# A change to a kernel

A Trainium2 kernel in raw Bass. Each change is traced through the code before it is run; then its result is given, and at the end why.

## The reference

~~~python
import numpy as np
import jax
import jax.numpy as jnp
def _softmax(x, axis=-1):
    return jax.nn.softmax(x, axis=axis)
def _gelu(x):
    return jax.nn.gelu(x, approximate=True)
def _silu(x):
    return jax.nn.silu(x)
def _sigmoid(x):
    return jax.nn.sigmoid(x)
def _layernorm(x, axis=-1, eps=1e-05):
    m = jnp.mean(x, axis=axis, keepdims=True)
    v = jnp.var(x, axis=axis, keepdims=True)
    return (x - m) / jnp.sqrt(v + eps)
def _scatter_add(tgt, idx, src, axis=0):
    return tgt.at[idx].add(src)
def _segment_sum(src, seg, n):
    return jax.ops.segment_sum(src, seg, n)
kernel_name = 'mk_rec_standalone_d1_rec_r8_48ca29'
def setup_inputs(seed: int=0):
    np.random.seed(seed)
    _w = jnp.asarray
    def _rec_inputs():
        import jax
        import jax.numpy as jnp
        _rk = jax.random.key(seed)
        r_inputs = 0.000470451 + 0.999764 * jax.random.normal(jax.random.fold_in(_rk, 1), (2048, 32, 64), jnp.float32)
        return r_inputs
    r_inputs = _rec_inputs()
    def _L0_rec_setup():
        import jax, jax.numpy as jnp
        import numpy as np
        NUM_FIELDS = 32
        EMB_DIM = 64
        BATCH = 1024
        key = jax.random.key(seed)
        inputs = jax.random.normal(key, (BATCH, NUM_FIELDS, EMB_DIM), dtype=jnp.float32)
        return {'inputs': inputs}
    _L0_rec_all = _L0_rec_setup()
    _L0_rec_in = {k: v for k, v in _L0_rec_all.items() if k in ()}
    del _L0_rec_all
    return {'r_inputs': r_inputs}
def reference(r_inputs):
    import jax
    import jax.numpy as jnp
    def _L0_rec_ref(inputs):
        import jax, jax.numpy as jnp
        import numpy as np
        NUM_FIELDS = 32
        EMB_DIM = 64
        BATCH = 1024
        F, D = (NUM_FIELDS, EMB_DIM)
        x = inputs.reshape(-1, F, D)
        B = x.shape[0]
        xt = jnp.transpose(x, (0, 2, 1))
        had = jnp.einsum('bhd,bmd->bhmd', xt, xt)
        had = had.reshape(B, F, D, D)
        iu, ju = jnp.triu_indices(D, k=1)
        V = had[:, :, iu, ju]
        return V.reshape(B, -1)
    y = _L0_rec_ref(r_inputs)
    return y
_drawn_inputs = setup_inputs
def setup_inputs(seed=0):
    import zlib
    import numpy as np
    out = dict(_drawn_inputs(seed))
    spreads = {}
    factors = {}
    for name, (base, spread) in spreads.items():
        noise = np.random.default_rng([zlib.crc32(name.encode()), seed]).standard_normal(out[name].shape)
        drawn = base * np.exp(spread * noise) if base else spread * noise
        out[name] = jnp.asarray(drawn.astype(out[name].dtype))
    for name, factor in factors.items():
        out[name] = (out[name] * factor).astype(out[name].dtype)
    return out
~~~

## The kernel

This version passes the check below.

~~~python
from contextlib import ExitStack
import concourse.bass as bass
from concourse import mybir
F32 = mybir.dt.float32
MULT = mybir.AluOpType.mult
P = 128
SLOTS = 2
BUFFERS = 2
HALVES = 2
GROUP = 8
PAD = 8
FIRST_GROUPS = (2, 2, 4, 8, 8, 8)
def row_order(D):
    upper = [(0, 1)] + [(i, 2) for i in range(1, D - 1, 2)] + [(D - 1, 1)]
    lower = [(i, 2) for i in range(D, 2 * D - 2, 2)] + [(2 * D - 2, 1)]
    order = []
    for n in range(max(len(upper), len(lower))):
        order += upper[n:n + 1] + lower[n:n + 1]
    return order
def build(nc: bass.Bass, x_dram: bass.AP, out_dram: bass.AP):
    batch, D, H = x_dram.shape
    F = H // 2
    ROWS = H - 1
    row_starts = [i * (H - 1) - i * (i - 1) // 2 for i in range(ROWS + 1)]
    PAIRS = row_starts[-1]
    TILES = batch // P
    W = 3 * D
    assert F == D and out_dram.shape[1] == F * PAIRS
    first_plan, f = [], 0
    for k in FIRST_GROUPS:
        first_plan.append((f, f + k))
        f += k
    plan = [(f, f + GROUP) for f in range(0, F, GROUP)]
    assert first_plan[-1][1] == F
    UNITS, FIRST_UNITS = len(plan), len(first_plan)
    order = row_order(D)
    assert sum(m for _, m in order) == ROWS
    STEPS = len(order)
    def first_unit(t):
        return 0 if t == 0 else FIRST_UNITS + (t - 1) * UNITS
    x_tiles = x_dram.rearrange("(t p) d h -> t p (d h)", p=P)
    out_tiles = out_dram.rearrange("(t p) n -> t p n", p=P)
    COPIES = 2 * HALVES
    with ExitStack() as ctx:
        x_rows = [ctx.enter_context(nc.sbuf_tensor(f"x_row{s}", [P, D * H], F32)) for s in range(SLOTS)]
        expanded = [ctx.enter_context(nc.sbuf_tensor(f"expanded{s}", [P, F * W + PAD], F32))
                    for s in range(SLOTS)]
        products = [ctx.enter_context(nc.sbuf_tensor(f"products{b}", [P, GROUP * PAIRS], F32))
                    for b in range(BUFFERS)]
        pads_set = ctx.enter_context(nc.semaphore("pads_set"))
        x_loaded = [ctx.enter_context(nc.semaphore(f"x_loaded{s}")) for s in range(SLOTS)]
        tile_expanded = ctx.enter_context(nc.semaphore("tile_expanded"))
        rows_computed = ctx.enter_context(nc.semaphore("rows_computed"))
        unit_stored = [ctx.enter_context(nc.semaphore(f"unit_stored{b}")) for b in range(BUFFERS)]
        block = ctx.enter_context(nc.Block())
        @block.gpsimd
        def _(pool):
            for s in range(SLOTS):
                nc.gpsimd.memset(expanded[s][:, F * W:F * W + PAD], 0.0).then_inc(pads_set, 1)
        @block.scalar
        def _(act):
            def load(t, slot):
                act.dma_start(x_rows[slot][:, :], x_tiles[t]).then_inc(x_loaded[slot], 16)
            def expand(slot):
                by_field = x_rows[slot][:, :].rearrange("p (d f two) -> p f two d", d=D, two=2)
                wide = expanded[slot][:, 0:F * W].rearrange("p (f w) -> p f w", w=W)
                for half in range(HALVES):
                    f0, f1 = half * F // HALVES, (half + 1) * F // HALVES
                    even, odd = by_field[:, f0:f1, 0, :], by_field[:, f0:f1, 1, :]
                    twice = wide[:, f0:f1, 0:2 * D].rearrange("p f (c d) -> p f c d", c=2)
                    nc.scalar.copy(twice, even.unsqueeze(2).broadcast_to([P, f1 - f0, 2, D])
                                   ).then_inc(tile_expanded, 1)
                    nc.scalar.copy(wide[:, f0:f1, 2 * D:3 * D], odd).then_inc(tile_expanded, 1)
            for t in range(SLOTS):
                load(t, t)
            for t in range(TILES):
                slot = t % SLOTS
                act.wait_ge(x_loaded[slot], 16 * (t // SLOTS + 1))
                if t >= SLOTS:
                    act.wait_ge(rows_computed, STEPS * first_unit(t - SLOTS + 1))
                expand(slot)
                if t + SLOTS < TILES:
                    act.wait_ge(tile_expanded, COPIES * (t + 1))
                    load(t + SLOTS, slot)
        @block.vector
        def _(dve):
            def multiply(slot, fields, buffer, i, m):
                f0, f1 = fields
                k, n = f1 - f0, ROWS - i
                odd = D if i >= D else 0
                pitch = products[buffer].shape[1]
                place = bass.AP(products[buffer], row_starts[i], [[pitch, P], [PAIRS, k], [n, m], [1, n]])
                pitch = expanded[slot].shape[1]
                first = bass.AP(expanded[slot], f0 * W + odd + i + 1, [[pitch, P], [W, k], [1, m], [1, n]])
                second = bass.AP(expanded[slot], (i % D) * W + D + i + 1,
                                 [[pitch, P], [0, k], [W + 1, m], [1, n]])
                return nc.vector.tensor_tensor(place, first, second, MULT)
            dve.wait_ge(pads_set, SLOTS)
            done = 0
            for t in range(TILES):
                for n, fields in enumerate(first_plan if t == 0 else plan):
                    c = first_unit(t) + n
                    if n == 0:
                        dve.wait_ge(tile_expanded, COPIES * (t + 1))
                    if c >= BUFFERS:
                        dve.wait_ge(unit_stored[c % BUFFERS], 16 * (c // BUFFERS))
                    for i, m in order:
                        if done > 1:
                            dve.wait_ge(rows_computed, done - 1)
                        multiply(t % SLOTS, fields, c % BUFFERS, i, m).then_inc(rows_computed, 1)
                        done += 1
        @block.sync
        def _(sp):
            def store(t, fields, buffer):
                f0, f1 = fields
                sp.dma_start(out_tiles[t][:, f0 * PAIRS:f1 * PAIRS],
                             products[buffer][:, 0:(f1 - f0) * PAIRS]).then_inc(unit_stored[buffer], 16)
            for t in range(TILES):
                for n, fields in enumerate(first_plan if t == 0 else plan):
                    c = first_unit(t) + n
                    sp.wait_ge(rows_computed, STEPS * (c + 1))
                    store(t, fields, c % BUFFERS)
            total = first_unit(TILES)
            for b in range(BUFFERS):
                sp.wait_ge(unit_stored[b], 16 * (total // BUFFERS))
def kernel(r_inputs):
    import numpy as np
    import concourse.bacc as bacc
    from concourse.bass_utils import run_bass_kernel_spmd
    x = np.ascontiguousarray(r_inputs)
    batch, fields, dim = x.shape
    nc = bacc.Bacc("TRN2", target_bir_lowering=False, num_devices=1)
    x_dram = nc.dram_tensor("x_dram", x.shape, mybir.dt.from_np(x.dtype), kind="ExternalInput").ap()
    out_dram = nc.dram_tensor("out_dram", (batch, fields * dim * (dim - 1) // 2), F32,
                              kind="ExternalOutput").ap()
    build(nc, x_dram, out_dram)
    result = run_bass_kernel_spmd(nc, [{"x_dram": x}], core_ids=[0])
    return result.results[0]["out_dram"]
~~~

## The check

Each version is built for the chip and then run in the instruction-level simulator with its race detector on. The run must end, and the outputs must be finite and agree with the reference within bounds. A version can fail by a data race, a semaphore race, a deadlock, NaN or inf, wrong values, a read of memory that it has not written, or a refusal by the build. The simulator fills memory that was never written with NaN and refuses most reads of bytes that still belong to an earlier tile.

## Change 1, to the kernel above

~~~diff
--- before.py
+++ after.py
@@ -6,17 +6,22 @@
 P = 128
 SLOTS = 2
 BUFFERS = 2
-HALVES = 2
 GROUP = 8
-PAD = 8
+PAD = 32
 FIRST_GROUPS = (2, 2, 4, 8, 8, 8)
-def row_order(D):
-    upper = [(0, 1)] + [(i, 2) for i in range(1, D - 1, 2)] + [(D - 1, 1)]
-    lower = [(i, 2) for i in range(D, 2 * D - 2, 2)] + [(2 * D - 2, 1)]
-    order = []
-    for n in range(max(len(upper), len(lower))):
-        order += upper[n:n + 1] + lower[n:n + 1]
-    return order
+def interleaved(*runs):
+    chains = []
+    for r0, r1 in runs:
+        chain = [(r0, 1)] if (r1 - r0) % 2 == 0 else []
+        chain += [(i, 2) for i in range(r0 + len(chain), r1 - 1, 2)] + [(r1 - 1, 1)]
+        chains.append(chain)
+    steps, last = [], {}
+    for n in range(max(len(chain) for chain in chains)):
+        for which, chain in enumerate(chains):
+            if n < len(chain):
+                steps.append((*chain[n], last.get(which)))
+                last[which] = len(steps) - 1
+    return steps
 def build(nc: bass.Bass, x_dram: bass.AP, out_dram: bass.AP):
     batch, D, H = x_dram.shape
     F = H // 2
@@ -24,7 +29,7 @@
     row_starts = [i * (H - 1) - i * (i - 1) // 2 for i in range(ROWS + 1)]
     PAIRS = row_starts[-1]
     TILES = batch // P
-    W = 3 * D
+    W = H - 1
     assert F == D and out_dram.shape[1] == F * PAIRS
     first_plan, f = [], 0
     for k in FIRST_GROUPS:
@@ -33,51 +38,55 @@
     plan = [(f, f + GROUP) for f in range(0, F, GROUP)]
     assert first_plan[-1][1] == F
     UNITS, FIRST_UNITS = len(plan), len(first_plan)
-    order = row_order(D)
-    assert sum(m for _, m in order) == ROWS
-    STEPS = len(order)
+    upper = interleaved((0, D // 2 + 1), (D // 2 + 1, D))
+    lower = interleaved((D, D + D // 2 + 1), (D + D // 2 + 1, ROWS))
     def first_unit(t):
         return 0 if t == 0 else FIRST_UNITS + (t - 1) * UNITS
     x_tiles = x_dram.rearrange("(t p) d h -> t p (d h)", p=P)
     out_tiles = out_dram.rearrange("(t p) n -> t p n", p=P)
-    COPIES = 2 * HALVES
+    COPIES = 3
     with ExitStack() as ctx:
         x_rows = [ctx.enter_context(nc.sbuf_tensor(f"x_row{s}", [P, D * H], F32)) for s in range(SLOTS)]
-        expanded = [ctx.enter_context(nc.sbuf_tensor(f"expanded{s}", [P, F * W + PAD], F32))
+        even_odd = [ctx.enter_context(nc.sbuf_tensor(f"even_odd{s}", [P, F * H + PAD], F32))
                     for s in range(SLOTS)]
+        even_twice = ctx.enter_context(nc.psum_tensor("even_twice", [P, SLOTS, F * W + PAD], F32))
         products = [ctx.enter_context(nc.sbuf_tensor(f"products{b}", [P, GROUP * PAIRS], F32))
                     for b in range(BUFFERS)]
-        pads_set = ctx.enter_context(nc.semaphore("pads_set"))
+        sbuf_pads_set = ctx.enter_context(nc.semaphore("sbuf_pads_set"))
+        psum_pads_set = ctx.enter_context(nc.semaphore("psum_pads_set"))
         x_loaded = [ctx.enter_context(nc.semaphore(f"x_loaded{s}")) for s in range(SLOTS)]
         tile_expanded = ctx.enter_context(nc.semaphore("tile_expanded"))
-        rows_computed = ctx.enter_context(nc.semaphore("rows_computed"))
+        upper_computed = ctx.enter_context(nc.semaphore("upper_computed"))
+        lower_computed = ctx.enter_context(nc.semaphore("lower_computed"))
         unit_stored = [ctx.enter_context(nc.semaphore(f"unit_stored{b}")) for b in range(BUFFERS)]
         block = ctx.enter_context(nc.Block())
-        @block.gpsimd
-        def _(pool):
-            for s in range(SLOTS):
-                nc.gpsimd.memset(expanded[s][:, F * W:F * W + PAD], 0.0).then_inc(pads_set, 1)
+        def place(buffer, k, i, m):
+            pitch = products[buffer].shape[1]
+            return bass.AP(products[buffer], row_starts[i], [[pitch, P], [PAIRS, k], [ROWS - i, m], [1, ROWS - i]])
+        def row_operand(slot, k, i, m):
+            pitch = even_odd[slot].shape[1]
+            return bass.AP(even_odd[slot], (i % D) * H + i + 1,
+                           [[pitch, P], [0, k], [H + 1, m], [1, ROWS - i]])
         @block.scalar
         def _(act):
             def load(t, slot):
                 act.dma_start(x_rows[slot][:, :], x_tiles[t]).then_inc(x_loaded[slot], 16)
             def expand(slot):
                 by_field = x_rows[slot][:, :].rearrange("p (d f two) -> p f two d", d=D, two=2)
-                wide = expanded[slot][:, 0:F * W].rearrange("p (f w) -> p f w", w=W)
-                for half in range(HALVES):
-                    f0, f1 = half * F // HALVES, (half + 1) * F // HALVES
-                    even, odd = by_field[:, f0:f1, 0, :], by_field[:, f0:f1, 1, :]
-                    twice = wide[:, f0:f1, 0:2 * D].rearrange("p f (c d) -> p f c d", c=2)
-                    nc.scalar.copy(twice, even.unsqueeze(2).broadcast_to([P, f1 - f0, 2, D])
-                                   ).then_inc(tile_expanded, 1)
-                    nc.scalar.copy(wide[:, f0:f1, 2 * D:3 * D], odd).then_inc(tile_expanded, 1)
+                even = by_field[:, :, 0, :]
+                both = even_odd[slot][:, 0:F * H].rearrange("p (f two d) -> p f two d", two=2, d=D)
+                twice = even_twice[:, slot, 0:F * W].rearrange("p (f w) -> p f w", w=W)
+                nc.scalar.copy(both, by_field).then_inc(tile_expanded, 1)
+                nc.scalar.copy(twice[:, :, 0:D - 1], even[:, :, 1:D]).then_inc(tile_expanded, 1)
+                nc.scalar.copy(twice[:, :, D - 1:W], even).then_inc(tile_expanded, 1)
             for t in range(SLOTS):
                 load(t, t)
             for t in range(TILES):
                 slot = t % SLOTS
                 act.wait_ge(x_loaded[slot], 16 * (t // SLOTS + 1))
                 if t >= SLOTS:
-                    act.wait_ge(rows_computed, STEPS * first_unit(t - SLOTS + 1))
+                    act.wait_ge(upper_computed, len(upper) * first_unit(t - SLOTS + 1))
+                    act.wait_ge(lower_computed, len(lower) * first_unit(t - SLOTS + 1))
                 expand(slot)
                 if t + SLOTS < TILES:
                     act.wait_ge(tile_expanded, COPIES * (t + 1))
@@ -85,18 +94,14 @@
         @block.vector
         def _(dve):
             def multiply(slot, fields, buffer, i, m):
-                f0, f1 = fields
-                k, n = f1 - f0, ROWS - i
-                odd = D if i >= D else 0
-                pitch = products[buffer].shape[1]
-                place = bass.AP(products[buffer], row_starts[i], [[pitch, P], [PAIRS, k], [n, m], [1, n]])
-                pitch = expanded[slot].shape[1]
-                first = bass.AP(expanded[slot], f0 * W + odd + i + 1, [[pitch, P], [W, k], [1, m], [1, n]])
-                second = bass.AP(expanded[slot], (i % D) * W + D + i + 1,
-                                 [[pitch, P], [0, k], [W + 1, m], [1, n]])
-                return nc.vector.tensor_tensor(place, first, second, MULT)
-            dve.wait_ge(pads_set, SLOTS)
-            done = 0
+                k = fields[1] - fields[0]
+                first = bass.AP(even_twice, slot * (F * W + PAD) + fields[0] * W + i,
+                                [[SLOTS * (F * W + PAD), P], [W, k], [1, m], [1, ROWS - i]])
+                return nc.vector.tensor_tensor(place(buffer, k, i, m), first, row_operand(slot, k, i, m), MULT)
+            for s in range(SLOTS):
+                nc.vector.memset(even_twice[:, s, F * W:F * W + PAD], 0.0).then_inc(psum_pads_set, 1)
+            dve.wait_ge(psum_pads_set, SLOTS)
+            dve.wait_ge(sbuf_pads_set, SLOTS)
             for t in range(TILES):
                 for n, fields in enumerate(first_plan if t == 0 else plan):
                     c = first_unit(t) + n
@@ -104,11 +109,34 @@
                         dve.wait_ge(tile_expanded, COPIES * (t + 1))
                     if c >= BUFFERS:
                         dve.wait_ge(unit_stored[c % BUFFERS], 16 * (c // BUFFERS))
-                    for i, m in order:
-                        if done > 1:
-                            dve.wait_ge(rows_computed, done - 1)
-                        multiply(t % SLOTS, fields, c % BUFFERS, i, m).then_inc(rows_computed, 1)
-                        done += 1
+                    for i, m, follows in upper:
+                        if follows is not None:
+                            dve.wait_ge(upper_computed, len(upper) * c + follows + 1)
+                        multiply(t % SLOTS, fields, c % BUFFERS, i, m).then_inc(upper_computed, 1)
+        @block.gpsimd
+        def _(pool):
+            def multiply(slot, fields, buffer, i, m):
+                k, r = fields[1] - fields[0], i - D
+                pitch = even_odd[slot].shape[1]
+                first = bass.AP(even_odd[slot], fields[0] * H + D + r + 1,
+                                [[pitch, P], [H, k], [1, m], [1, ROWS - i]])
+                second = bass.AP(even_odd[slot], r * H + D + r + 1,
+                                 [[pitch, P], [0, k], [H + 1, m], [1, ROWS - i]])
+                return nc.gpsimd.tensor_tensor(place(buffer, k, i, m), first, second, MULT)
+            for s in range(SLOTS):
+                nc.gpsimd.memset(even_odd[s][:, F * H:F * H + PAD], 0.0).then_inc(sbuf_pads_set, 1)
+            pool.wait_ge(sbuf_pads_set, SLOTS)
+            for t in range(TILES):
+                for n, fields in enumerate(first_plan if t == 0 else plan):
+                    c = first_unit(t) + n
+                    if n == 0:
+                        pool.wait_ge(tile_expanded, COPIES * t + 1)
+                    if c >= BUFFERS:
+                        pool.wait_ge(unit_stored[c % BUFFERS], 16 * (c // BUFFERS))
+                    for i, m, follows in lower:
+                        if follows is not None:
+                            pool.wait_ge(lower_computed, len(lower) * c + follows + 1)
+                        multiply(t % SLOTS, fields, c % BUFFERS, i, m).then_inc(lower_computed, 1)
         @block.sync
         def _(sp):
             def store(t, fields, buffer):
@@ -118,7 +146,8 @@
             for t in range(TILES):
                 for n, fields in enumerate(first_plan if t == 0 else plan):
                     c = first_unit(t) + n
-                    sp.wait_ge(rows_computed, STEPS * (c + 1))
+                    sp.wait_ge(upper_computed, len(upper) * (c + 1))
+                    sp.wait_ge(lower_computed, len(lower) * (c + 1))
                     store(t, fields, c % BUFFERS)
             total = first_unit(TILES)
             for b in range(BUFFERS):
~~~

### Trace

**Step 1. The diff, hunk by hunk.**
- Constants: `HALVES` goes; `PAD` 8 → 32. `row_order` gives way to `interleaved`, whose steps are (row, m, index of the step it follows).
- `W` 96 → 63. `order`/`STEPS` become `upper` and `lower`. `COPIES` 4 → 3.
- `expanded` becomes SBUF `even_odd[s]` (2080 floats) and PSUM `even_twice` [128, 2, 2048].
- `pads_set` splits into `sbuf_pads_set` and `psum_pads_set`; `rows_computed` splits into `upper_computed` and `lower_computed`.
- The old gpsimd block goes; `place` becomes a shared helper, `row_operand` a helper that only vector calls.
- `expand`: three ScalarE copies, two of them into PSUM. The slot-reuse wait becomes two waits.
- Vector: PSUM pad memsets, upper rows only, reads PSUM and SBUF.
- Gpsimd: SBUF pad memsets, then the lower rows from SBUF.
- Sync: two waits before each store.

**Step 2. Space.** D=32, H=64, F=32, ROWS=63, PAIRS=2016. SBUF per partition: 16384 + 16640 + 129024 = 162048 bytes, well under about 208 KiB. PSUM: F*W+PAD = 2016+32 = 2048 floats = 8192 bytes per slot, 16384 for two, exactly the 16 KiB. Slot 0 is banks 0–3 and slot 1 is banks 4–7.

**Step 3. Row chains.** `interleaved((0,17),(17,32))`: length 17 is odd, so pairs 0,2,…,14, then (16,1). Length 15: pairs 17,…,29, then (31,1). Lower (32,49): pairs 32,…,46, then (48,1). (49,63): length 14 is even, so (49,1), pairs 50,…,60, then (62,1). All 63 rows are covered once. A pair's second row writes one element too many, into the first element of row i+2. That row is the next step of the same chain, and each chain ends with m=1. No spill reaches another chain, the other engine or the next field.

**Step 4. Are the spills overwritten in order?** Step (2,2) follows step 0 and waits `upper_computed >= len(upper)*c + 0 + 1`. For c=0 that is 1. `len(upper)` is 9+8=17; for c=1 the same step waits for 18. `len(lower)` is 9+8=17 too. Each semaphore has one incrementing engine. The Trainium skill's TensorE page gives ScalarE/VectorE as strict FIFO and GpSimd as FIFO per Q7 core, and a Pool semaphore counts after all cores have signalled. The count therefore names the step. Closed by the `follows` waits.

**Step 5. Values.** Output (f,a,b) is x[b%32, 2f+(a≥32)] · x[b%32, 2(a%32)+(b≥32)]. `even_twice` entry j holds even[(j+1)%32]: copies `0:31` take even[1:32] and `31:63` take even[0:32]. First operand at i+j has b=i+1+j, which matches. `row_operand` at a*64+b gives even[b] or odd[b-32], which matches. Pool: `fields[0]*H + D + r + 1` gives odd[r+1…31], and the second operand is the same for row field r. For a=32, b=33 both read odd[1]. Correct.

**Step 6. Over-reads.** Upper, m=2, f=31: the last index is 31*63+63 = 2016, the first PSUM pad float. Lower, f=31: 31*64+64 = 2048, the first SBUF pad float. `row_operand` ends at 30*64+64 = 1984. DVE waits for `psum_pads_set` and pool for `sbuf_pads_set` before any multiply. Nothing unwritten is read.

**Step 7. Operand legality.** DVE takes one PSUM input and one SBUF input, both from partition 0. Pool has only SBUF operands. PSUM writes are F32. Patterns have four dims, as before. ScalarE copies cross banks; the skill allows one instruction to read several banks, and does not say for these writes that they may not span banks.

**Step 8. Tile handoff.** Pool waits `COPIES*t + 1`: 1, 4, …, 46 for t=15. The first copy in `expand` writes `even_odd`, all that pool reads. DVE waits 3(t+1). Before t=2, ScalarE waits for 17*first_unit(1) = 102 on both counters, so both readers of slot 0 are done. `load` waits for 3(t+1) copies before overwriting `x_rows`. No gap.

**Step 9. Stores.** Sync waits for 17(c+1) on both counters. Writers of c=2 wait 16 on `unit_stored[0]`, and the last unit c=65 waits 512 on buffer 1. Total is 66 units, 33 per buffer, so the final wait is 528. The wait graph runs load → expand → multiply → store with no cycle.

**Step 10. PSUM banks during the steady state.** Can ScalarE write a bank that DVE reads? At t=1 it writes banks 4–7 while DVE reads banks 0–3. At t=2 it returns to 0–3 after DVE's 102 steps. Separated by the 8192-byte slot and the `upper_computed` wait.

**Step 11. PSUM banks at the start.** DVE runs `nc.vector.memset(even_twice[:, s, F * W:F * W + PAD], 0.0)`: floats 2016–2047, bank 3 for s=0 and bank 7 for s=1. ScalarE at t=0 writes floats 0–2015 of slot 0, whose last 480 lie in bank 3. What orders them? ScalarE waits only for `x_loaded[0] >= 16`. `psum_pads_set` is waited on by DVE alone, and the load does not depend on it. At t=1 bank 7 has the same pair: `if t >= SLOTS` skips the counters. The bytes are disjoint, yet bank and all quadrants are the same. The Trainium skill's PSUM page counts two engines on one bank × quadrant as a collision even on disjoint columns, and says to guard by bank. The old pads were in SBUF, where their disjoint bytes sufficed. In time, the memsets come at kernel start and the copies after a 1 MiB load, so actual overlap is unlikely; order by semaphores is absent.

**Step 12. Weighing.** Values, chains, pads and counts all hold. The single fault is the unordered pad memset against ScalarE's first PSUM copies in banks 3 and 7. If the detector judges bank conflicts by order, it is met at tile 0 on every schedule; if it needs overlap in time or shared bytes, the kernel would pass. The forecast is a data race by PSUM bank, with substantial doubt.

Verdict before the run: it fails with a data race (chance of passing: 46 in 100).

### Result

The version failed with a data race.

~~~text
PsumBankConflict: PSUM bank conflict (core 0): Activation WRITE(even_twice) and the earlier DVE WRITE(even_twice) both use PSUM bank 3, partitions 0-31, and nothing orders them: the earlier instruction is DVE instruction #1 and engine Activation is only synchronized with DVE instructions through #0.
Prior Instruction I-176 : DVE Memset out=[dt.float32@even_twice_set+2016:[[4096, 128], [1, 32]]] mode=Const constant=0  update:S[psum_pads_set]++1
Current Instruction I-56 : ACT TensorCopy out=[dt.float32@even_twice_set:[[4096, 128], [63, 32], [1, 31]]] in=[dt.float32@x_row0_set+64:[[2048, 128], [2, 32], [64, 31]]]  update:S[tile_expanded]++1
~~~

## Trying a fix

Step 11 found it. The DVE Memset at even_twice+2016, a write to bank 3, has only `psum_pads_set`; Activation's TensorCopy never waits on it. Bank 7 pairs alike at t=1. ScalarE must wait for `SLOTS` pad increments before its first `expand`, covering both banks.

~~~diff
--- before.py
+++ after.py
@@ -82,4 +82,5 @@
             for t in range(SLOTS):
                 load(t, t)
+            act.wait_ge(psum_pads_set, SLOTS)
             for t in range(TILES):
                 slot = t % SLOTS
~~~

A count of 2 proves both vector memsets complete before any ScalarE write to banks 3 or 7. The memsets wait for nothing, so no cycle forms, and both loads are still issued first. From t=2 the `upper_computed` wait separates the banks. The remaining risk is a hidden fault, such as the ScalarE copies that span four banks or the Pool products with spills. The counts traced show none, so passing is likely. Chance of passing: 88 in 100.

The patched version passed the check.

The pass confirms that ordering both memsets before ScalarE's first `expand` clears the fault; the patched version was not run on a chip. The patch cures it with a real wait. It orders slightly more than needed: tile 0's copy into SBUF `even_odd`, which the pool waits for, is held too, as are bank 3's writes for bank 7's memset. The wait could stand before the first PSUM copy instead. No part of the change is given up.

## Why change 1 failed

The rule that decides is the one on the Trainium skill's PSUM page: two engines on one bank and quadrant need an order, even on disjoint bytes. In the first kernel the pads lay in SBUF, where disjoint bytes were enough.

A chip raises `PSUM_COLLISION`, and mostly drops a colliding write, only when accesses overlap in time. Here short memsets at kernel start face copies behind a 1 MiB load, so an actual collision is improbable, but in the failing version no semaphore excludes it.

The trace in hindsight. Step 11 decided it. The result settles step 12's doubt: the checker judges a bank conflict by order, not by overlap in time.

Step 6 is false in one number. "`row_operand` ends at 30*64+64 = 1984" holds only for the m=2 steps. The step (31,1) reads up to 31*64 + 32 + 31 = 2047, still inside the 2048 written floats, so its conclusion stands.

The other counts recount correctly: 17 steps per unit on each engine, 102, 46, 66 units, 512 and 528. Step 7 left open whether ScalarE writes may span banks; the patched version keeps those writes and passes, which settles it for the build and the simulator, not for the chip.

To carry over. When a buffer with a separately written pad moves from SBUF to PSUM, compute the bank of the pad and of the data beside it. If the two share a bank and a quadrant and different engines access them, reading or writing, look for semaphore waits that order the accesses, even where the bytes are disjoint.
